# A change to a kernel

A Trainium2 kernel in Tile for eight cores. Each change is traced through the code before it is run; then its result is given, and at the end why.

## The inputs

From the reference program:

~~~python
kernel_name = 'mk_vit_tower_d1_tok_img768_r4_8f8e4e'
~~~

The reference program's inputs, by name, type and shape, before any split over the cores:

~~~text
x: bfloat16 [64, 3, 224, 224]
L0_tok_W: bfloat16 [192, 768]
L0_tok_b: bfloat16 [192]
L0_attn_qkv_w: bfloat16 [576, 192]
L0_attn_proj_w: bfloat16 [192, 192]
L0_attn_proj_b: bfloat16 [192]
L0_attn_rpe_w: bfloat16 [16, 8]
L0_ffn_w_fc_sh: bfloat16 [192, 192]
L0_ffn_w_proj_sh: bfloat16 [192, 192]
L0_ffn_w1: bfloat16 [8, 192, 192]
L0_ffn_w2: bfloat16 [8, 192, 192]
L0_ffn_router_w: bfloat16 [8, 192]
L0_ffn_balance_bias: bfloat16 [8]
~~~

## The kernel

This version passes the check below.

~~~python
from contextlib import ExitStack
import numpy as np
import ml_dtypes
import concourse.bass as bass
from concourse import bass_isa
import concourse.tile as tile
from concourse import mybir
BF = mybir.dt.bfloat16
F32 = mybir.dt.float32
ACT = mybir.ActivationFunctionType
ALU = mybir.AluOpType
AX = mybir.AxisListType
NPBF = ml_dtypes.bfloat16
def input_shard_spec():
    return {"x": (("core_a", "core_b", "hbm"), None, None, None)}
def _buckets():
    al, be, ga = 1.9, 3.8, 15.2
    hgt = 14
    co = np.stack(np.meshgrid(np.arange(hgt), np.arange(hgt), indexing="ij"), -1).reshape(-1, 2).astype(np.float64)
    d = np.round(np.sqrt(((co[:, None] - co[None]) ** 2).sum(-1)))
    li = np.minimum(np.round(al + np.log(np.maximum(d, 1e-9) / al) / np.log(ga / al) * (be - al)), be).astype(np.int64)
    b = np.where(d <= al, np.round(d).astype(np.int64), li)
    return b - b.min()
def _consts():
    bk = _buckets()
    assert bk.max() == 3
    perm = np.array([ph * 14 + pw for pw in range(14) for ph in range(14)])
    bk = bk[perm][:, perm]
    mask = np.zeros((126, 2, 196), np.float32)
    bc = np.zeros((126, 5, 196), np.float32)
    for m in range(3):
        for rm in range(3):
            for ph in range(14):
                p = m * 42 + rm * 14 + ph
                for pw in range(14):
                    if pw % 3 == rm:
                        mask[p, :, pw * 14 + ph] = 1.0
                for b in range(5):
                    pw = 3 * b + rm
                    if pw < 14:
                        bc[p, b] = bk[pw * 14 + ph] == m
    return mask.astype(NPBF), bc.astype(NPBF)
BLK = {0: [(0, 42), (42, 42), (84, 42), (126, 42), (168, 28)], 1: [None, None, (84, 42), (126, 42), (168, 28)]}
JT = [(0, 128), (128, 68)]
CH = [(0, 4), (4, 3)]
SEND = [(0, 4), (4, 2), (6, 1)]
LIMIT = 128
def reserve(busy, t, d):
    k = 0
    while k < len(busy) and busy[k][0] < t + d:
        t = max(t, busy[k][1])
        k += 1
    while k > 0 and busy[k - 1][0] > t:
        k -= 1
    busy.insert(k, (t, t + d))
    del busy[:-40]
    return t
class Plan:
    def __init__(self):
        self.items = []
    def add(self, fn, pe=0.0, post=(), deps=(), prio=0, ring=None, mode="f", nr=1, rel=None):
        it = dict(fn=fn, pe=pe, post=post, deps=[d for d in deps if d is not None], prio=prio, ring=ring, mode=mode, nr=nr, rel=rel, done=None, n=len(self.items))
        self.items.append(it)
        return it
    def run(self, rings, filler=None):
        pe, eng = 0.0, {}
        slots = {k: [0.0] * n for k, n in rings.items()}
        mode = "f"
        left = list(self.items)
        while left:
            best = None
            for it in left:
                if any(d["done"] is None for d in it["deps"]):
                    continue
                st = max([pe] + [d["done"] for d in it["deps"]])
                if it["ring"]:
                    st = max(st, slots[it["ring"]][it["nr"] - 1])
                key = (st if st > pe + 60 else pe, it["prio"], it["n"])
                if best is None or key < best[0]:
                    best = (key, it, st)
            _, it, st = best
            left.remove(it)
            if filler and it["pe"]:
                d = 430 if pe < 5000 else 240
                while st - pe > d + 300:
                    filler()
                    pe += d
            it["fn"]()
            if it["pe"]:
                if filler and not it["ring"] and it["mode"] == "r":
                    filler = None
                if it["mode"] != mode:
                    st += 110
                    mode = it["mode"]
                pe = st + it["pe"]
                t = pe
            else:
                t = st
            free = None
            for k, (e, d) in enumerate(it["post"]):
                t = reserve(eng.setdefault(e, []), t + 130, d) + d
                if it["rel"] == k + 1:
                    free = t
            if free is None:
                free = t
            it["done"] = t + (130 if it["post"] else 0)
            if it["ring"]:
                sl = slots[it["ring"]]
                del sl[:it["nr"]]
                sl += [free + 60] * it["nr"]
        return pe
def kernel(tc, ins, outs):
    nc = tc.nc
    x = ins["x"]
    out = outs[0]
    maskN, bcN = _consts()
    maskD = nc.inline_tensor(maskN.reshape(126, 392), name="maskD")
    bcD = nc.inline_tensor(bcN.reshape(126, 980), name="bcD")
    idD = nc.inline_tensor(np.eye(128, dtype=np.float32).astype(NPBF), name="idD")
    with (
        tc.sbuf_pool(name="const", bufs=1) as cp,
        tc.sbuf_pool(name="big", bufs=1) as bp,
        tc.sbuf_pool(name="work", bufs=2) as wp,
        tc.psum_pool(name="ps_s", bufs=1) as ps_s,
        tc.psum_pool(name="ps_a", bufs=1) as ps_a,
        tc.psum_pool(name="ps_m", bufs=3) as ps_m,
        ExitStack() as ctx,
    ):
        ep_ctx = tc.sbuf_pool(name="early", bufs=1)
        ep = ep_ctx.__enter__()
        LP = {}
        warm = cp.tile([1, 1], F32, name="warm")
        nc.vector.memset(warm[:], 0.0)
        nc.scalar.activation(warm[:], warm[:], ACT.Exp)
        xt = ep.tile([120, 3, 16, 224], BF, name="xt")
        xv = x[:, :, :, :].rearrange("n c (ph py) w -> n ph c (py w)", py=16)
        def load_x_(ns):
            for n in ns:
                r0 = 64 * (n // 4) + 14 * (n % 4)
                nc.sync.dma_start(out=xt[r0:r0 + 14].rearrange("p c a b -> p c (a b)"), in_=xv[n])
        load_x_(range(4))
        ident = cp.tile([128, 128], BF, name="ident")
        nc.gpsimd.dma_start(out=ident[:], in_=idD[:, :])
        W = cp.tile([96, 2, 768], BF, name="W")
        nc.sync.dma_start(out=W[:], in_=ins["L0_tok_W"][:, :].rearrange("(a p) k -> p a k", p=96))
        tokb = cp.tile([128, 192], BF, name="tokb")
        nc.vector.memset(tokb[:], 0.0)
        nc.scalar.dma_start(out=tokb[0:1, :], in_=ins["L0_tok_b"][:].unsqueeze(0))
        one0 = cp.tile([128, 112], BF, name="one0")
        nc.vector.memset(one0[:], 0.0)
        nc.vector.memset(one0[0:1, :], 1.0)
        qkvw = cp.tile([96, 6, 192], BF, name="qkvw")
        nc.sync.dma_start(out=qkvw[:], in_=ins["L0_attn_qkv_w"][:, :].rearrange("(a p) k -> p a k", p=96))
        load_x_(range(4, 8))
        rpe = cp.tile([128, 8], BF, name="rpe")
        nc.vector.memset(rpe[:], 0.0)
        for r in range(4):
            nc.scalar.dma_start(out=rpe[32 * r:32 * r + 16, :], in_=ins["L0_attn_rpe_w"][:, :])
        maskS = cp.tile([126, 2, 196], BF, name="maskS")
        nc.sync.dma_start(out=maskS[:].rearrange("p a b -> p (a b)"), in_=maskD[:, :])
        bcS = cp.tile([126, 5, 196], BF, name="bcS")
        nc.sync.dma_start(out=bcS[:].rearrange("p a b -> p (a b)"), in_=bcD[:, :])
        pw_ = cp.tile([96, 2, 192], BF, name="pw_")
        nc.sync.dma_start(out=pw_[:], in_=ins["L0_attn_proj_w"][:, :].rearrange("(a p) k -> p a k", p=96))
        rw = cp.tile([8, 192], BF, name="rw")
        nc.sync.dma_start(out=rw[:], in_=ins["L0_ffn_router_w"][:, :])
        bb = cp.tile([112, 8], BF, name="bb")
        nc.sync.dma_start(out=bb[:], in_=ins["L0_ffn_balance_bias"][:].unsqueeze(0).to_broadcast([112, 8]))
        w1 = cp.tile([96, 2, 1536], BF, name="w1")
        w1v = ins["L0_ffn_w1"][:, :, :].rearrange("e (a p) h -> p a e h", a=2)
        for a in range(2):
            nc.sync.dma_start(out=w1[:, a].rearrange("p (e h) -> p e h", e=8), in_=w1v[:, a])
        w2 = cp.tile([128, 12, 192], BF, name="w2")
        nc.sync.dma_start(out=w2[:], in_=ins["L0_ffn_w2"][:, :, :].rearrange("e h c -> (e h) c").rearrange("(p k) c -> p k c", k=12))
        wf = cp.tile([96, 2, 192], BF, name="wf")
        nc.sync.dma_start(out=wf[:], in_=ins["L0_ffn_w_fc_sh"][:, :].rearrange("(a p) k -> p a k", a=2))
        wq = cp.tile([96, 2, 192], BF, name="wq")
        nc.sync.dma_start(out=wq[:], in_=ins["L0_ffn_w_proj_sh"][:, :].rearrange("(a p) k -> p a k", a=2))
        ones1 = cp.tile([128, 1], BF, name="ones1")
        nc.vector.memset(ones1[:], 1.0)
        mhalf = cp.tile([112, 1], F32, name="mhalf")
        nc.vector.memset(mhalf[:], -0.5)
        WT = cp.tile([128, 6, 192], BF, name="WT")
        wqk = cp.tile([96, 2, 2, 12, 32], BF, name="wqk")
        nc.vector.memset(wqk[:], 0.0)
        wv = cp.tile([96, 2, 192], BF, name="wv")
        wp_ = cp.tile([97, 2, 192], BF, name="wp_")
        rwT = cp.tile([96, 2, 8], BF, name="rwT")
        rr = cp.tile([128, 3, 42], BF, name="rr")
        nc.sync.dma_start(out=wp_[96:97, 1, :], in_=ins["L0_attn_proj_b"][:].unsqueeze(0))
        zero = cp.tile([128, 512], BF, name="zero")
        nc.vector.memset(zero[:], 0.0)
        wps = ps_s.tile([128, 512], F32, tag="s0", name="wps")
        def warm_pe():
            nc.tensor.matmul(wps[:], lhsT=zero[:, 0:128], rhs=zero[:], start=True, stop=True)
        pl = Plan()
        add = pl.add
        cpy = {"A": nc.scalar.copy, "V": nc.vector.tensor_copy, "G": nc.gpsimd.tensor_copy}
        def wt(k):
            def f():
                pt = ps_m.tile([128, 2, 96], BF, tag="mm", name="pt")
                for a in range(2):
                    nc.tensor.transpose(pt[:, a, :], W[:, a, k * 128:(k + 1) * 128], ident[0:96, 0:96])
                cpy["A" if k % 2 else "V"](WT[:, k, :], pt[:].rearrange("p a b -> p (a b)"))
            return f
        load_x = add(lambda: None, post=[("dma", 6800)])
        load_x2 = add(lambda: None, post=[("dma4", 12800)])
        load_q = add(lambda: None, post=[("dma2", 9300)])
        load_w = add(lambda: None, post=[("dma3", 8200)])
        WTi = [add(wt(k), pe=160, post=[("A" if k % 2 else "V", 260)], ring="mm", prio=-2, deps=[load_w]) for k in range(6)]
        def qkvprep(a):
            def f():
                pt = ps_m.tile([96, 2, 96], BF, tag="mm", name="pt2")
                for s in range(2):
                    nc.tensor.transpose(pt[:, s, :], qkvw[:, a, s * 96:(s + 1) * 96], ident[0:96, 0:96])
                if a < 4:
                  with tc.issue_after(H["last", "V"].ins):
                    dst = wqk[:, :, a // 2, (a % 2) * 6:(a % 2) * 6 + 6, 0:16]
                    src = pt[:].rearrange("p s (h d) -> p s h d", d=16)
                    if a < 2:
                        nc.vector.tensor_scalar_mul(dst, src, 0.25)
                    else:
                        nc.vector.tensor_copy(dst, src)
                else:
                    nc.scalar.copy(wv[:, :, (a - 4) * 96:(a - 3) * 96], pt[:])
            return f
        def rrprep():
            with tc.issue_after(H["last", "G"].ins):
                nc.gpsimd.tensor_tensor(
                    rr[:], rpe[:, 0:3].unsqueeze(2).to_broadcast([128, 3, 42]),
                    rpe[:, 3:4].unsqueeze(2).to_broadcast([128, 3, 42]), ALU.subtract,
                )
        def projprep(a):
            def f():
                pt = ps_m.tile([96, 2, 96], BF, tag="mm", name="pt3")
                for s in range(2):
                    nc.tensor.transpose(pt[:, s, :], pw_[:, a, s * 96:(s + 1) * 96], ident[0:96, 0:96])
                nc.vector.tensor_copy(wp_[0:96, :, a * 96:(a + 1) * 96], pt[:])
            return f
        def rwprep():
            pt = ps_m.tile([96, 2, 8], BF, tag="mm", name="pt4")
            for s in range(2):
                nc.tensor.transpose(pt[:, s, :], rw[:, s * 96:(s + 1) * 96], ident[0:8, 0:8])
            nc.vector.tensor_copy(rwT[:], pt[:])
        pT = [ep.tile([128, 6, 7, 2, 56], BF, name="pT%d" % f) for f in range(2)]
        xr = ep.tile([120, 3, 14, 16, 16], BF, name="xr")
        def ln(src, hn, stat_src=None):
            st = wp.tile([112, 6], F32, tag="st", name="st", bufs=4)
            mv = wp.tile([112, 2], F32, tag="mv", name="mv", bufs=4)
            rs = wp.tile([112, 1], F32, tag="rs", name="rs", bufs=4)
            nc.vector.bn_stats(st[:], src if stat_src is None else stat_src)
            nc.vector.bn_aggr(mv[:], st[:])
            nc.vector.tensor_scalar_add(mv[:, 1:2], mv[:, 1:2], 1e-5)
            nc.gpsimd.tensor_tensor(rs[:], mv[:, 1:2], mhalf[:], ALU.pow)
            nc.vector.tensor_scalar(hn[:], src, mv[:, 0:1], rs[:], op0=ALU.subtract, op1=ALU.mult)
        LNP = [("V", 270), ("V", 280), ("V", 180), ("G", 250), ("V", 270)]
        H = {}
        QKVW, RR = [], []
        def build_a(hf, prio):
            b0 = 64 * hf
            copies, PT = {}, []
            for c in range(3):
                for g in range(2):
                    e = "VAVGAV"[c * 2 + g] if hf == 0 else "GVGAGG"[c * 2 + g]
                    def cf(c=c, g=g, e=e):
                        src = xt[b0:b0 + 56, c, :, g * 112:g * 112 + 112].rearrange("p y (w q) -> p w y q", q=16)
                        H["last", e] = cpy[e](xr[b0:b0 + 56, c, 7 * g:7 * g + 7], src)
                    copies[c, g] = add(cf, post=[(e, {"V": 1000, "A": 1600, "G": 1650}[e])], deps=[load_x] if hf == 0 else [load_x2] if e == "G" else [load_x2, H[0]["embeds"][-1]], prio=prio - 3)
            for c in range(3):
                for g in range(2):
                    for u in range(2):
                        e = "A" if u == 0 else "V"
                        def tf(c=c, g=g, u=u, e=e):
                            pt = ps_m.tile([128, 7, 56], BF, tag="mm", name="ptp")
                            for w in range(7):
                                nc.tensor.transpose(
                                    pt[:, w, :],
                                    xr[b0:b0 + 56, c, g * 7 + w, u * 8:u * 8 + 8, :].rearrange("p a b -> p (a b)"),
                                    ident[b0:b0 + 56, b0:b0 + 56],
                                )
                            cpy[e](pT[hf][:, c * 2 + u, :, g, :], pt[:])
                        PT.append(add(tf, pe=330, post=[(e, 430)], deps=[copies[c, g], H[0]["first"] if hf else None], ring="mm", prio=prio, mode="x"))
            if hf == 0:
                QKVW[:] = [add(qkvprep(a), pe=120, post=[("V" if a < 4 else "A", 280)], ring="mm", prio=prio + 0.5, deps=[load_q] + PT) for a in range(6)]
                RR.append(add(rrprep, post=[("G", 300)], prio=prio + 0.5, deps=[load_q] + PT))
            h = bp.tile([112, 7, 192], F32, tag="h%d" % hf, name="h")
            hT = bp.tile([97, 2, 4, 14, 14], BF, tag="hT%d" % hf, name="hT")
            HT = []
            for t in range(7):
                box = {}
                def ef(t=t, box=box):
                    pm = ps_m.tile([112, 192], F32, tag="mm", name="pm")
                    for k in range(6):
                        nc.tensor.matmul(
                            pm[:], lhsT=pT[hf][:, k, t].rearrange("p g a -> p (g a)"), rhs=WT[:, k, :],
                            start=(k == 0), stop=False,
                        )
                    nc.tensor.matmul(pm[:], lhsT=one0[:], rhs=tokb[:], start=False, stop=True)
                    nc.scalar.copy(h[:, t, :], pm[:])
                    box["hn"] = wp.tile([112, 192], BF, tag="hn%d" % hf, name="hn", bufs=7)
                    ln(h[:, t, :], box["hn"], pm[:])
                em = add(ef, pe=650, post=LNP[1:], rel=1, deps=PT + WTi, ring="mm", prio=prio + 1)
                def hf_(t=t, box=box):
                    pt = ps_m.tile([96, 2, 112], BF, tag="mm", name="pth")
                    for s in range(2):
                        nc.tensor.transpose(pt[:, s, :], box["hn"][:, s * 96:(s + 1) * 96], ident[0:112, 0:112])
                    for half in range(2):
                        nc.scalar.copy(
                            hT[0:96, :, :, 7 * half + t, :],
                            pt[:, :, 56 * half:56 * half + 56].rearrange("p s (i a) -> p s i a", i=4),
                        )
                HT.append(add(hf_, pe=130, post=[("A", 150), ("A", 150)], deps=[em], ring="mm", prio=prio))
            hTf = hT[0:96].rearrange("p s i a b -> p s (i a b)")
            qT = bp.tile([128, 3, 784], BF, tag="qT%d" % hf, name="qT")
            kT = bp.tile([128, 3, 784], BF, tag="kT%d" % hf, name="kT")
            QKV = {}
            V = bp.tile([128, 4, 2, 12, 17], BF, tag="V%d" % hf, name="v")
            nc.gpsimd.memset(V[:, :, :, :, 16:17].rearrange("p a b h d -> p (a b h) d"), 1.0)
            for n in range(2):
                ns = slice(n * 392, n * 392 + 392)
                for m in range(3):
                    for qk, dst in ((0, qT), (1, kT)):
                        def qf(n=n, ns=ns, m=m, qk=qk, dst=dst):
                            pm = ps_m.tile([128, 392], F32, tag="mm", name="pmq")
                            for s in range(2):
                                nc.tensor.matmul(
                                    pm[:], lhsT=wqk[:, s, qk, 4 * m:4 * m + 4, :].rearrange("p a b -> p (a b)"),
                                    rhs=hTf[:, s, ns], start=(s == 0), stop=(s == 1),
                                )
                            cpy["A" if qk == 0 else "V"](dst[:, m, ns], pm[:])
                        QKV[n, m, qk] = add(qf, pe=400, post=[("A", 390) if qk == 0 else ("V", 480)], deps=HT + QKVW, ring="mm", prio=prio + (0 if n == 0 else 1.2))
                for i in (2 * n, 2 * n + 1):
                    for jt, (j0, jn) in enumerate(JT):
                        def vf(i=i, jt=jt, j0=j0, jn=jn):
                            pm = ps_m.tile([128, 192], F32, tag="mm", name="pmv")
                            js = slice(i * 196 + j0, i * 196 + j0 + jn)
                            for s in range(2):
                                nc.tensor.matmul(pm[0:jn], lhsT=hTf[:, s, js], rhs=wv[:, s, :], start=(s == 0), stop=(s == 1))
                            nc.scalar.copy(V[0:jn, i, jt, :, 0:16], pm[0:jn].rearrange("p (h d) -> p h d", d=16))
                        QKV[i, jt] = add(vf, pe=210, post=[("A", 220)], deps=HT + QKVW, ring="mm", prio=prio + (0.5 if n == 0 else 1.4))
            aN = bp.tile([128, 2, 4, 192], BF, tag="aN%d" % hf, name="aN")
            H[hf] = dict(h=h, qT=qT, kT=kT, V=V, aN=aN, QKV=QKV, embeds=HT, first=QKV[0, 1])
        def build_attn(hf, prio):
            qT, kT, V, aN, QKV = (H[hf][k] for k in ("qT", "kT", "V", "aN", "QKV"))
            units = []
            for pr in range(2):
                a, b = 2 * pr, 2 * pr + 1
                units += [[(a, 0), (a, 1)], [(b, 0), (b, 1)], [(a, 2), (b, 2)]]
            D = {}
            rzA = bp.tile([128, 2, 6, 2, 4], F32, tag="rz%d" % hf, name="rz")
            nc.gpsimd.memset(rzA[:], 1.0)
            def lrep(u, rs_):
                if u not in D:
                    D[u] = wp.tile([126, 4, 2, 196], BF, tag="D", name="D")
                for r in rs_:
                    pl_ = ps_m.tile([128, 2, 196], F32, tag="mm", name="pl")
                    for s, (i, m) in enumerate(units[u]):
                        nc.tensor.matmul(
                            pl_[0:126, s, :], lhsT=rr[32 * r:32 * r + 32].rearrange("p a b -> p (a b)"),
                            rhs=qT[32 * r:32 * r + 32, m, i * 196:i * 196 + 196], start=True, stop=True,
                        )
                    nc.vector.tensor_tensor(D[u][:, r], pl_[0:126], maskS[:], ALU.mult)
            def av_(u, P):
                av = ps_a.tile([128, 2, 2, 4, 17], F32, tag="av", name="av")
                for s, (i, m) in enumerate(units[u]):
                    for r in range(4):
                        hd = 4 * m + r
                        for it, (i0, n_) in enumerate(JT):
                            for jt, (j0, jn) in enumerate(JT):
                                nc.tensor.matmul(
                                    av[0:n_, it, s, r, :], lhsT=P[jt][0:jn, r, s, i0:i0 + n_],
                                    rhs=V[0:jn, i, jt, hd, :], start=(jt == 0), stop=(jt == 1),
                                )
                (i0_, m0), (i1_, m1) = units[u]
                for it, (_, n_) in enumerate(JT):
                    rz = rzA[:, it, u]
                    nc.vector.reciprocal(rz[0:n_], av[0:n_, it, :, :, 16])
                    if i0_ == i1_:
                        dst = aN[0:n_, it, i0_, 64 * m0:64 * m0 + 128].rearrange("p (s r d) -> p s r d", s=2, d=16)
                    else:
                        dst = aN[0:n_, it, i0_:i1_ + 1, 64 * m0:64 * m0 + 64].rearrange("p s (r d) -> p s r d", d=16)
                    nc.vector.tensor_tensor(
                        dst, av[0:n_, it, :, :, 0:16], rz[0:n_].unsqueeze(3).to_broadcast([n_, 2, 4, 16]), ALU.mult,
                    )
            def qk_(u, jt, S):
                j0, jn = JT[jt]
                for r in range(4):
                    S.append(ps_s.tile([128, 2, 196], F32, tag="s%d" % r, name="S"))
                for s, (i, m) in enumerate(units[u]):
                    for r in range(4):
                        nc.tensor.matmul(
                            S[r][0:jn, s, :], lhsT=kT[32 * r:32 * r + 32, m, i * 196 + j0:i * 196 + j0 + jn],
                            rhs=qT[32 * r:32 * r + 32, m, i * 196:i * 196 + 196],
                            start=(s == 0), stop=False, skip_group_check=True,
                        )
            def be_(u, jt, S, P):
                j0, jn = JT[jt]
                Pj = wp.tile([128, 4, 2, 196], BF, tag="P%d" % jt, name="P")
                blks = [(bi, bk) for bi, bk in enumerate(BLK[jt]) if bk]
                for r in range(4):
                    for bi, (b0, bn) in blks:
                        nc.tensor.matmul(
                            S[r][0:jn, :, b0:b0 + bn], lhsT=bcS[:, bi, j0:j0 + jn],
                            rhs=D[u][:, r, :, b0:b0 + bn], start=False, stop=(bi == 4), skip_group_check=True,
                        )
                    nc.scalar.activation(Pj[0:jn, r], S[r][0:jn], ACT.Exp)
                P[jt] = Pj
            def need(u, kinds):
                d = []
                for i, m in units[u]:
                    if "qk" in kinds:
                        d += [QKV[i // 2, m, 0], QKV[i // 2, m, 1]]
                    if "q" in kinds:
                        d += [QKV[i // 2, m, 0]]
                    if "v" in kinds:
                        d += [QKV[i, 0], QKV[i, 1]]
                return d
            nu = len(units)
            L = {}
            def add_l(u, rs_, deps, pr):
                L[u, rs_] = add(lambda: lrep(u, rs_), pe=230, post=[("V", 480), ("V", 480)], deps=deps + RR, ring="mm", nr=2, prio=pr, mode="r")
            AVI = list(H[0]["AVI"]) if hf else []
            npre = len(AVI)
            add_l(0, (0, 1), need(0, "q") + [H[0]["lastq"] if hf else None], prio)
            add_l(0, (2, 3), need(0, "q") + [L[0, (0, 1)]], prio)
            prev_be = H[0].get("be") if hf else None
            for u in range(nu):
                P = {}
                bes = []
                for jt in range(2):
                    S = []
                    q_ = add(lambda u=u, jt=jt, S=S: qk_(u, jt, S), pe=230, deps=need(u, ["qk"]) + [prev_be], prio=prio + u * 0.01, mode="r")
                    H[hf]["lastq"] = q_
                    if u + 1 < nu:
                        add_l(u + 1, (0, 1) if jt == 0 else (2, 3), need(u + 1, "q") + [q_], prio + u * 0.01)
                    nb = 5 if jt == 0 else 3
                    prev_be = add(
                        lambda u=u, jt=jt, S=S, P=P: be_(u, jt, S, P), pe=4 * nb * 43,
                        post=[("A", 380)] * 2 if jt == 0 else [("A", 380)] * 3, deps=[q_, L[u, (0, 1)], L[u, (2, 3)]] + (AVI[npre + u - 2:npre + u - 1] if npre + u >= 2 else []), prio=prio + u * 0.01,
                    )
                    bes.append(prev_be)
                AVI.append(add(lambda u=u, P=P: av_(u, P), pe=1000, post=[("V", 600)], deps=bes + need(u, "v") + AVI[-1:], prio=prio + u * 0.01 + 0.005))
            flag = {}
            def check():
                ok = wp.tile([128, 96], F32, tag="ok", name="ok", bufs=1)
                okp = wp.tile([128, 1], BF, tag="okp", name="okp", bufs=1)
                rzf = rzA[:].rearrange("p a b c d -> p (a b c d)")
                nc.vector.tensor_scalar(ok[:], rzf, 1e-25, None, op0=ALU.is_ge)
                nc.vector.scalar_tensor_tensor(ok[:], rzf, 1e15, ok[:], ALU.is_le, ALU.mult)
                nc.vector.tensor_reduce(okp[:], ok[:], AX.X, ALU.min)
                flag["p"] = okp
            def count():
                pc = ps_m.tile([128, 1], F32, tag="mm", name="pc")
                nc.tensor.matmul(pc[0:1, :], lhsT=flag["p"][:], rhs=ones1[:], start=True, stop=True)
                fl = bp.tile([1, 1], mybir.dt.int32, tag="fl%d" % hf, name="fl")
                nc.vector.tensor_copy(fl[:], pc[0:1, :])
                flag["t"] = fl
            def redo():
                v = nc.values_load(flag["t"][0:1, 0:1], min_val=0, max_val=128)
                with tc.If(v < LIMIT, preferred_fallthrough_block=False):
                    with tc.For_i(0, 4) as i:
                        with tc.For_i(0, 3) as m:
                            redo_one(i, m)
            def redo_one(i, m):
                Df = wp.tile([126, 4, 196], BF, tag="Df", name="Df", bufs=1)
                P = [wp.tile([128, 4, 196], BF, tag="Pf%d" % jt, name="Pf", bufs=1) for jt in range(2)]
                qf = wp.tile([128, 196], BF, tag="qf", name="qf", bufs=1)
                kf = wp.tile([128, 196], BF, tag="kf", name="kf", bufs=1)
                nc.vector.tensor_copy(qf[:], qT[:].rearrange("p m i -> p (m i)")[:, bass.ds(m * 784 + i * 196, 196)])
                nc.vector.tensor_copy(kf[:], kT[:].rearrange("p m i -> p (m i)")[:, bass.ds(m * 784 + i * 196, 196)])
                for r in range(4):
                    pl_ = ps_m.tile([128, 196], F32, tag="mm", name="plf")
                    nc.tensor.matmul(
                        pl_[0:126], lhsT=rr[32 * r:32 * r + 32].rearrange("p a b -> p (a b)"),
                        rhs=qf[32 * r:32 * r + 32, :], start=True, stop=True,
                    )
                    nc.vector.tensor_tensor(Df[:, r], pl_[0:126], maskS[:, 0], ALU.mult)
                for r in range(4):
                    T = [wp.tile([128, 196], F32, tag="T%d" % jt, name="T", bufs=1) for jt in range(2)]
                    M = wp.tile([128, 196], F32, tag="M", name="M", bufs=1)
                    nc.vector.memset(T[1][:], -3.0e38)
                    for jt, (j0, jn) in enumerate(JT):
                        S = ps_m.tile([128, 196], F32, tag="mm", name="Sf")
                        nc.tensor.matmul(
                            S[0:jn], lhsT=kf[32 * r:32 * r + 32, j0:j0 + jn],
                            rhs=qf[32 * r:32 * r + 32, :],
                            start=True, stop=False, skip_group_check=True,
                        )
                        for bi, bk in enumerate(BLK[jt]):
                            if bk:
                                nc.tensor.matmul(
                                    S[0:jn, bk[0]:bk[0] + bk[1]], lhsT=bcS[:, bi, j0:j0 + jn],
                                    rhs=Df[:, r, bk[0]:bk[0] + bk[1]], start=False, stop=(bi == 4), skip_group_check=True,
                                )
                        nc.vector.tensor_copy(T[jt][0:jn], S[0:jn])
                    nc.vector.tensor_tensor(M[:], T[0][:], T[1][:], ALU.max)
                    nc.gpsimd.partition_all_reduce(M[:], M[:], 128, bass_isa.ReduceOp.max)
                    for jt, (j0, jn) in enumerate(JT):
                        nc.vector.tensor_tensor(T[jt][0:jn], T[jt][0:jn], M[0:jn], ALU.subtract)
                        nc.scalar.activation(P[jt][0:jn, r], T[jt][0:jn], ACT.Exp)
                av = ps_m.tile([128, 2, 4, 17], F32, tag="mm", name="avf")
                rz = wp.tile([128, 2, 4], F32, tag="rzf", name="rzf", bufs=1)
                for r in range(4):
                    for it, (i0, n_) in enumerate(JT):
                        for jt, (j0, jn) in enumerate(JT):
                            nc.tensor.matmul(
                                av[0:n_, it, r, :], lhsT=P[jt][0:jn, r, i0:i0 + n_],
                                rhs=V[0:jn].rearrange("p i j h d -> p (i j h d)")[:, bass.ds(i * 408 + m * 68 + (jt * 204 + r * 17), 17)],
                                start=(jt == 0), stop=(jt == 1),
                            )
                for it, (_, n_) in enumerate(JT):
                    nc.vector.reciprocal(rz[0:n_, it], av[0:n_, it, :, 16])
                    nc.vector.tensor_tensor(
                        aN[0:n_, it].rearrange("p i c -> p (i c)")[:, bass.ds(i * 192 + m * 64, 64)].rearrange("p (r d) -> p r d", d=16),
                        av[0:n_, it, :, 0:16], rz[0:n_, it].unsqueeze(2).to_broadcast([n_, 4, 16]), ALU.mult,
                    )
            CK = add(check, post=[("V", 120), ("V", 170), ("V", 170), ("x%d" % hf, 500)], deps=AVI[npre:], prio=prio + 1)
            CN = add(count, pe=30, post=[("V", 100), ("x%d" % hf, 900)], deps=[CK], ring="mm", rel=1, prio=prio + 1)
            H[hf]["AV"] = [add(redo, pe=400, deps=[CN], prio=prio + 1.5)]
            AVI.extend([H[hf]["AV"][0]])
            H[hf]["be"] = prev_be
            H[hf]["AVI"] = AVI[:-1]
        def build_moe(hf, prio, mprio, gate):
            h, aN, AVI = H[hf]["h"], H[hf]["aN"], H[hf]["AV"]
            st_ = {}
            def begin():
                st_["aT"] = bp.tile([97, 2, 7, 2, 4, 14], BF, tag="hT%d" % hf, name="aT")
                nc.gpsimd.memset(st_["aT"][96:97, 1], 1.0)
                st_["h2"] = bp.tile([112, 7, 192], F32, tag="h2%d" % hf, name="h2")
                st_["xT"] = bp.tile([96, 2, 784], BF, tag="xT%d" % hf, name="xT")
            B = add(begin, deps=gate, prio=prio - 1)
            AT = []
            for i in range(4):
                def af(i=i):
                    pt = ps_m.tile([96, 2, 196], BF, tag="mm", name="pta")
                    for it, (i0, n_) in enumerate(JT):
                        for s in range(2):
                            nc.tensor.transpose(pt[:, s, i0:i0 + n_], aN[0:n_, it, i, s * 96:(s + 1) * 96], ident[0:n_, 0:n_])
                    for s in range(2):
                        (nc.scalar.copy if s == 0 else nc.vector.tensor_copy)(
                            st_["aT"][0:96, s, :, :, i, :].rearrange("p t g a -> p g t a"),
                            pt[:, s].rearrange("p (g t a) -> p g t a", g=2, t=7),
                        )
                AT.append(add(af, pe=260, post=[("V", 270)], deps=[B, AVI[0]], ring="mm", prio=prio))
            XT = []
            for t in range(7):
                box = {}
                def pf(t=t, box=box):
                    aT, h2 = st_["aT"], st_["h2"]
                    pm = ps_m.tile([112, 192], F32, tag="mm", name="pmp")
                    nc.tensor.matmul(pm[:], lhsT=aT[0:96, 0, t].rearrange("p g i a -> p (g i a)"), rhs=wp_[0:96, 0, :], start=True, stop=False)
                    nc.tensor.matmul(pm[:], lhsT=aT[:, 1, t].rearrange("p g i a -> p (g i a)"), rhs=wp_[:, 1, :], start=False, stop=True)
                    nc.vector.tensor_tensor(h2[:, t, :], pm[:], h[:, t, :], ALU.add)
                    box["xn"] = wp.tile([112, 192], BF, tag="hn%d" % hf, name="xn", bufs=7)
                    ln(h2[:, t, :], box["xn"])
                pi = add(pf, pe=230, post=LNP, rel=1, deps=AT + PW, ring="mm", prio=prio)
                def xf(t=t, box=box):
                    pt = ps_m.tile([96, 2, 112], BF, tag="mm", name="ptx")
                    for s in range(2):
                        nc.tensor.transpose(pt[:, s, :], box["xn"][:, s * 96:(s + 1) * 96], ident[0:112, 0:112])
                    nc.scalar.copy(st_["xT"][:, :, t * 112:(t + 1) * 112], pt[:])
                XT.append(add(xf, pe=130, post=[("A", 240)], deps=[pi], ring="mm", prio=prio))
            def rt(name, shape=(112, 7, 8), dt=F32):
                return wp.tile(list(shape), dt, tag="rt" + name, name=name)
            def bc8(t_):
                return t_.to_broadcast([112, 7, 8])
            def router():
                xT = st_["xT"]
                lg = ps_m.tile([112, 7, 8], F32, tag="mm", name="lg")
                for t in range(7):
                    for s in range(2):
                        nc.tensor.matmul(lg[:, t, :], lhsT=xT[:, s, t * 112:(t + 1) * 112], rhs=rwT[:, s, :], start=(s == 0), stop=(s == 1))
                sc = rt("sc")
                nc.scalar.activation(sc[:], lg[:], ACT.Exp, scale=-1.0)
                nc.vector.tensor_scalar_add(sc[:], sc[:], 1.0)
                nc.vector.reciprocal(sc[:], sc[:])
                sel = rt("sel")
                nc.vector.tensor_tensor(sel[:], sc[:], bb[:].unsqueeze(1).to_broadcast([112, 7, 8]), ALU.add)
                top = rt("top")
                for t in range(7):
                    nc.vector.max(top[:, t, :], sel[:, t, :])
                nc.vector.memset(top[:, :, 2:8], 3.0e38)
                rest = rt("rest")
                for t in range(7):
                    nc.vector.match_replace(rest[:, t, :], top[:, t, :], sel[:, t, :], -3.0e38)
                comb = rt("comb")
                nc.vector.tensor_tensor(comb[:], rest[:], sel[:], ALU.not_equal)
                nc.vector.tensor_tensor(comb[:], comb[:], sc[:], ALU.mult)
                tw = rt("tw", (112, 7, 1))
                nc.vector.tensor_reduce(tw[:], comb[:], AX.X, ALU.add)
                nc.vector.tensor_scalar_add(tw[:], tw[:], 1e-20)
                nc.vector.reciprocal(tw[:], tw[:])
                cw = rt("cw")
                nc.vector.tensor_tensor(cw[:], comb[:], bc8(tw[:]), ALU.mult)
                ce = wp.tile([112, 56, 16], BF, tag="ce", name="ce", bufs=2)
                nc.gpsimd.tensor_copy(ce[:], cw[:].rearrange("p t e -> p (t e)").unsqueeze(2).to_broadcast([112, 56, 16]))
                st_["ce"] = ce
            R = add(router, pe=500, post=[("A", 150), ("V", 3600), ("G", 900)], rel=1, deps=XT + PW, ring="mm", prio=prio)
            def cbt():
                cev = st_["ce"][:].rearrange("p (t e) r -> p t (e r)", t=7)
                st_["cb"] = LP["lp"].tile([128, 784], BF, tag="cb", name="cb", bufs=2)
                pt = ps_m.tile([128, 7, 112], BF, tag="mm", name="ptc")
                for t in range(7):
                    nc.tensor.transpose(pt[:, t, :], cev[:, t, :], ident[0:112, 0:112])
                nc.scalar.copy(st_["cb"][:], pt[:].rearrange("p a b -> p (a b)"))
            CB = add(cbt, pe=430, post=[("A", 720)], deps=[R, SWAP], ring="mm", prio=prio)
            for ci, (g0, gn) in enumerate(CH):
                w = gn * 112
                ns = slice(g0 * 112, g0 * 112 + w)
                pr = mprio + ci * 0.1
                cst = {}
                def mb(cst=cst, ci=ci, gn=gn):
                    cst["hS"] = LP["lp"].tile([128, 14, gn * 112], BF, tag="hS%d" % ci, name="hS")
                    cst["yo"] = bp.tile([112, gn, 192], BF, tag="yo%d%d" % (hf, ci), name="yo")
                MB = add(mb, deps=XT[g0:g0 + gn] + [SWAP] + LP.get("UP", []) + LP.get(("DN", ci), []), prio=pr)
                groups = [(12, 13)] + [(2 * k, 2 * k + 1) for k in range(6)]
                UP, SC = [], []
                for gi, grp in enumerate(groups):
                    mm_ = 96 if gi == 0 else 128
                    prs = []
                    for j, slot in enumerate(grp):
                        def uf(j=j, slot=slot, gi=gi, mm_=mm_, w=w, ns=ns, cst=cst):
                            xT = st_["xT"]
                            pm = ps_m.tile([128, 448], F32, tag="mm", name="pmu")
                            for s in range(2):
                                lhsT = wf[:, s, j * 96:(j + 1) * 96] if gi == 0 else w1[:, s, slot::12]
                                nc.tensor.matmul(pm[0:mm_, 0:w], lhsT=lhsT, rhs=xT[:, s, ns], start=(s == 0), stop=(s == 1))
                            nc.scalar.activation(cst["hS"][0:mm_, slot, 0:w], pm[0:mm_, 0:w], ACT.Relu)
                        prs.append(add(uf, pe=w + 20, post=[("A", w * 0.84 + 60)], deps=[MB], ring="mm", prio=pr))
                    se = "G" if gi in (0, 3, 5) else "V"
                    def qf2(grp=grp, mm_=mm_, w=w, cst=cst, se=se):
                        hv = cst["hS"][0:mm_, grp[0]:grp[1] + 1, 0:w]
                        (nc.gpsimd if se == "G" else nc.vector).tensor_tensor(hv, hv, hv, ALU.mult)
                    UP.append(add(qf2, post=[(se, w * (3.3 if se == "G" else 1.06) + 60)], deps=prs, prio=pr))
                    if gi:
                        def cf2(grp=grp, w=w, ns=ns, cst=cst):
                            hv = cst["hS"][:, grp[0]:grp[1] + 1, 0:w]
                            nc.vector.tensor_tensor(hv, hv, st_["cb"][:, ns].unsqueeze(1).to_broadcast([128, 2, w]), ALU.mult)
                        SC.append(add(cf2, post=[("V", w * 1.06 + 60)], deps=[UP[-1], CB], prio=pr))
                LP["UP"] = UP
                DN = []
                for t in range(g0, g0 + gn):
                    def df(t=t, g0=g0, cst=cst):
                        hS = cst["hS"]
                        ts = slice((t - g0) * 112, (t - g0 + 1) * 112)
                        pm = ps_m.tile([112, 192], F32, tag="mm", name="pmy")
                        for j in range(2):
                            nc.tensor.matmul(pm[:], lhsT=hS[0:96, 12 + j, ts], rhs=wq[:, j, :], start=(j == 0), stop=False)
                        for k in range(12):
                            nc.tensor.matmul(pm[:], lhsT=hS[:, k, ts], rhs=w2[:, k, :], start=False, stop=(k == 11))
                        nc.vector.tensor_tensor(cst["yo"][:, t - g0, :], pm[:], st_["h2"][:, t, :], ALU.add)
                    DN.append(add(df, pe=1400, post=[("V", 270)], deps=UP + SC, ring="mm", prio=pr + 0.05))
                LP["DN", ci] = DN
                for si, (p0, pn) in enumerate(SEND):
                    if not g0 <= p0 < g0 + gn:
                        continue
                    def sf(p0=p0, pn=pn, g0=g0, cst=cst, si=si):
                        cc, evs = LP["cc"]
                        ev = evs[hf, si]
                        k = hf * len(SEND) + si
                        yf = cst["yo"][:, p0 - g0:p0 - g0 + pn].rearrange("p t c -> p (t c)")
                        cc.remote_dma_broadcast_einops(ev[:], yf, remote_sem=cc.sems[k], repeat="R p f -> S p R f")
                        cc.wait_inc(cc.sems[k], 16, acquire=[ev[:]])
                        ov = out[:, :, :].rearrange("(r f i) (a g t) c -> f g (i a) r (t c)", r=8, f=2, a=14, g=2)
                        for half in range(2):
                            nc.sync.dma_start(out=ov[hf, half, :, :, p0 * 192:(p0 + pn) * 192], in_=ev[56 * half:56 * half + 56])
                    LP["SF"] = [add(sf, deps=[OPEN] + DN[p0 - g0:p0 - g0 + pn] + LP.get("SF", []), prio=mprio - 50)]
        build_a(0, 0)
        build_a(1, 20)
        build_attn(0, 10)
        PW = [add(projprep(a), pe=120, post=[("V", 280)], ring="mm", prio=25, deps=H[1]["embeds"]) for a in range(2)]
        PW.append(add(rwprep, pe=80, post=[("V", 100)], ring="mm", prio=25, deps=H[1]["embeds"]))
        def swap():
            ep_ctx.__exit__(None, None, None)
            LP["lp"] = ctx.enter_context(tc.sbuf_pool(name="late", bufs=1, reuse_waits="tile"))
        SWAP = add(swap, deps=H[1]["embeds"], prio=-100)
        build_attn(1, 30)
        def open_cc():
            evs = {
                (f, si): LP["lp"].tile([112, 8, pn * 192], BF, tag="ev%d%d" % (f, si), name="ev")
                for f in range(2) for si, (_, pn) in enumerate(SEND)
            }
            cc = ctx.enter_context(
                tc.collective(replica_groups=[list(range(8))], shared_outs=[e[:] for e in evs.values()], sems=2 * len(SEND))
            )
            LP["cc"] = cc, evs
        OPEN = add(open_cc, deps=[SWAP, H[1]["AV"][0]], prio=-100)
        build_moe(0, 40, 50, H[0]["AV"])
        build_moe(1, 35, 60, H[1]["AV"])
        with tc.manual_schedule(engines={mybir.EngineType.PE}):
            est = pl.run({"mm": 3}, warm_pe)
            print("EST", est)
~~~

## The check

Each version is built for the chip and then run in the instruction-level simulator with its race detector on. The run must end, and the outputs must be finite and agree with the reference within bounds. A version can fail by a data race, a semaphore race, a deadlock, NaN or inf, wrong values, a read of memory that it has not written, or a refusal by the build. The simulator fills memory that was never written with NaN and refuses most reads of bytes that still belong to an earlier tile. Tile gives a tile its slot at its first write; tiles of one tag take their slots in the order in which the code first writes them, while other ready work may be reordered; a deadlock over slots is found when the kernel is built.

## Change 1, to the kernel above

~~~diff
--- before.py
+++ after.py
@@ -2,7 +2,7 @@
 import numpy as np
 import ml_dtypes
 import concourse.bass as bass
-from concourse import bass_isa
+from concourse import bass_isa, libnrt
 import concourse.tile as tile
 from concourse import mybir
 BF = mybir.dt.bfloat16
@@ -611,7 +611,6 @@
                 cst = {}
                 def mb(cst=cst, ci=ci, gn=gn):
                     cst["hS"] = LP["lp"].tile([128, 14, gn * 112], BF, tag="hS%d" % ci, name="hS")
-                    cst["yo"] = bp.tile([112, gn, 192], BF, tag="yo%d%d" % (hf, ci), name="yo")
                 MB = add(mb, deps=XT[g0:g0 + gn] + [SWAP] + LP.get("UP", []) + LP.get(("DN", ci), []), prio=pr)
                 groups = [(12, 13)] + [(2 * k, 2 * k + 1) for k in range(6)]
                 UP, SC = [], []
@@ -648,22 +647,35 @@
                             nc.tensor.matmul(pm[:], lhsT=hS[0:96, 12 + j, ts], rhs=wq[:, j, :], start=(j == 0), stop=False)
                         for k in range(12):
                             nc.tensor.matmul(pm[:], lhsT=hS[:, k, ts], rhs=w2[:, k, :], start=False, stop=(k == 11))
-                        nc.vector.tensor_tensor(cst["yo"][:, t - g0, :], pm[:], st_["h2"][:, t, :], ALU.add)
+                        si, o = next((si, t - p0) for si, (p0, pn) in enumerate(SEND) if p0 <= t < p0 + pn)
+                        yo = LP["ev"][hf, si][:, 0, o * 192:(o + 1) * 192]
+                        nc.vector.tensor_tensor(yo, pm[:], st_["h2"][:, t, :], ALU.add)
                     DN.append(add(df, pe=1400, post=[("V", 270)], deps=UP + SC, ring="mm", prio=pr + 0.05))
                 LP["DN", ci] = DN
                 for si, (p0, pn) in enumerate(SEND):
                     if not g0 <= p0 < g0 + gn:
                         continue
                     def sf(p0=p0, pn=pn, g0=g0, cst=cst, si=si):
-                        cc, evs = LP["cc"]
-                        ev = evs[hf, si]
-                        k = hf * len(SEND) + si
-                        yf = cst["yo"][:, p0 - g0:p0 - g0 + pn].rearrange("p t c -> p (t c)")
-                        cc.remote_dma_broadcast_einops(ev[:], yf, remote_sem=cc.sems[k], repeat="R p f -> S p R f")
-                        cc.wait_inc(cc.sems[k], 16, acquire=[ev[:]])
+                        cc, ev, k = LP["cc"], LP["ev"][hf, si], hf * len(SEND) + si
                         ov = out[:, :, :].rearrange("(r f i) (a g t) c -> f g (i a) r (t c)", r=8, f=2, a=14, g=2)
-                        for half in range(2):
-                            nc.sync.dma_start(out=ov[hf, half, :, :, p0 * 192:(p0 + pn) * 192], in_=ev[56 * half:56 * half + 56])
+                        for arm in tc.SwitchCoreId([mybir.EngineType.Pool, mybir.EngineType.SP], n=128):
+                            rank = arm.logical % 8
+                            cores = [
+                                libnrt.logical_to_physical_core_id(arm.logical - rank + q) for q in range(8)
+                            ]
+                            masks = [libnrt.get_dma_mask_from_physical(c, cores[0]) for c in cores]
+                            if rank:
+                                to = libnrt.PhysicalAddress.from_phys(cores[0])
+                                cc.remote_dma(
+                                    ev[:, rank], ev[:, 0], remote_sem=cc.sems[k], pid=to.pnc, routing_id=to.rid,
+                                    dma_engine_mask=masks[rank],
+                                )
+                            else:
+                                if k == 0:
+                                    cc.wait_entry_barrier(synchronizes=[ev[:, 1:8]])
+                                cc.wait_inc(cc.sems[k], sum(m.bit_count() for m in masks[1:]), acquire=[ev[:]])
+                                for half in range(2):
+                                    nc.sync.dma_start(out=ov[hf, half, :, :, p0 * 192:(p0 + pn) * 192], in_=ev[56 * half:56 * half + 56])
                     LP["SF"] = [add(sf, deps=[OPEN] + DN[p0 - g0:p0 - g0 + pn] + LP.get("SF", []), prio=mprio - 50)]
         build_a(0, 0)
         build_a(1, 20)
@@ -673,17 +685,17 @@
         def swap():
             ep_ctx.__exit__(None, None, None)
             LP["lp"] = ctx.enter_context(tc.sbuf_pool(name="late", bufs=1, reuse_waits="tile"))
+            LP["ev"] = {
+                (f, si): LP["lp"].tile([112, 8, pn * 192], BF, tag="ev%d%d" % (f, si), name="ev")
+                for f in range(2) for si, (_, pn) in enumerate(SEND)
+            }
         SWAP = add(swap, deps=H[1]["embeds"], prio=-100)
         build_attn(1, 30)
         def open_cc():
-            evs = {
-                (f, si): LP["lp"].tile([112, 8, pn * 192], BF, tag="ev%d%d" % (f, si), name="ev")
-                for f in range(2) for si, (_, pn) in enumerate(SEND)
-            }
             cc = ctx.enter_context(
-                tc.collective(replica_groups=[list(range(8))], shared_outs=[e[:] for e in evs.values()], sems=2 * len(SEND))
+                tc.collective(replica_groups=[list(range(8))], shared_outs=[e[:] for e in LP["ev"].values()], sems=2 * len(SEND))
             )
-            LP["cc"] = cc, evs
+            LP["cc"] = cc
         OPEN = add(open_cc, deps=[SWAP, H[1]["AV"][0]], prio=-100)
         build_moe(0, 40, 50, H[0]["AV"])
         build_moe(1, 35, 60, H[1]["AV"])
~~~

### Trace

1. The diff, hunk by hunk.
 - Import: adds `libnrt`.
 - `mb`: drops the four `yo` tiles from `bp`.
 - `df`: the down-projection result now lands in `LP["ev"][hf, si][:, 0, o*192:(o+1)*192]`.
 - `sf`: the broadcast becomes a `tc.SwitchCoreId` over Pool and SP with 128 arms. Ranks 1 to 7 send `ev[:, 0]` to `ev[:, rank]` of `cores[0]`. Rank 0 waits and stores.
 - `swap`: allocates the six `ev` tiles.
 - `open_cc`: shares those tiles and stores only `cc`.

2. Who defines `LP["ev"]` before `df` reads it? `df` runs after `UP + SC`, those run after `MB`, and `MB` depends on `[SWAP]`. `swap` sets the dictionary after opening the late pool. The name exists in time.

3. Indices in `df`.
 - t=0: SEND (0,4), si=0, o=0, columns 0:192.
 - t=3: si=0, o=3, columns 576:768, the end of a 4*192 = 768 tile.
 - t=4: si=1, o=0. t=5: si=1, o=1, columns 192:384 of 384.
 - t=6: si=2, o=0, columns 0:192 of 192.

 The generator has its own scope for `si` and `p0`, so nothing leaks from it. `hf` is the argument of `build_moe`. Every column of slot 0 is written exactly once.

4. Operand legality: VectorE reads `pm` from PSUM and `h2` from SBUF, and writes bf16 to SBUF. One tensor input comes from PSUM, which the Trainium skill's PSUM page allows. The output partitions are 0:112 in dim 0, with a contiguous run of 192 in the free dimension.

5. Space: `yo` took (4+3)*192*2 = 2688 bytes per half, 5376 in all, and that is freed. The `ev` tiles keep shape, tags and pool; they are only created earlier. No growth.

6. Could the earlier creation of `ev` give a slot deadlock? Each tag `ev%d%d` has one tile and one buffer, so no tile waits for a sibling. The early pool is closed after `H[1]["embeds"]`, and no later item reads `xt`, `xr` or `pT`: the attention and MoE parts use `qT`, `kT`, `V`, `h`. A first write by `df` has only those finished readers to wait for.

7. Can a local write to `ev[:, 0]` meet a remote write? Remote destinations are `ev[:, rank]` with rank 1 to 7, so slot 0 receives none. For pn=4, slot 0 is bytes 0:1536 of each partition and slot 1 starts at byte 1536. The writes are disjoint, whether `df` falls before or after `open_cc`.

8. Is the send ordered after its producer? `sf` depends on `DN[p0 - g0:p0 - g0 + pn]`. For si=1, g0=4 and p0=4 give DN[0:2], which is t=4,5; for si=2, DN[2:3], which is t=6. The source `ev[:, 0]` is a tracked tile, so the read carries a dependency on the VectorE writes. Nothing rewrites it later, so a late read at the sender is harmless.

9. Semaphore counts. Each k = hf*3+si has its own semaphore, 0 to 5, out of `sems=2 * len(SEND)` = 6. Rank 0 waits for `sum(m.bit_count() for m in masks[1:])`; a sender on rank q passes `masks[q]`, built from the same physical pair. If each engine named by a mask posts one increment, the wait is met only by the full set. The old wait of 16 covered eight senders including the core itself; the new sum covers seven, and rank 0 makes no copy to itself. The Trainium skill's DMA page warns that only the full count means all data landed, and that DMAs in flight should not share a count ambiguously. Here the total over seven senders is required and no semaphore is reused, so an intermediate value passes nothing. How `remote_dma` counts per engine is not in the printed lines.

10. Does a sender start before rank 0's `ev` bytes are free? The printed lines give an explicit `cc.wait_entry_barrier(synchronizes=[ev[:, 1:8]])` only to rank 0, at k=0. Sender arms rely on whatever `remote_dma` does inside an open collective; that line is not printed. The old broadcast had no explicit barrier either, so some built-in wait plausibly exists, and rank 0, which never sends, takes its own explicitly. This stays open.

11. Later rounds on rank 0: k=1 to 5 have no barrier call, only `wait_inc(..., acquire=[ev[:]])`. Each names its own tile, and all six tiles are in `shared_outs`. The first arm in the chain is k=0, since `LP["SF"]` links si 0,1,2 of hf 0 and then hf 1. The barrier thus comes before every later round.

12. Does rank 0 read anything unwritten? The store reads `ev[56*half:56*half+56]` over all eight slots: slot 0 from `df`, slots 1 to 7 from the senders, acquired in full. Other ranks read only slot 0. The `r` axis of `ov` matches slot = rank, with rank 0 in slot 0, the same order as the old `R`.

13. Deadlock: senders wait on nothing from rank 0 except entry. Rank 0 waits for sends that depend on local work only. Waits on rank 0's Pool or SP delay its own squares or stores but hold up no sender. No cycle appears.

14. Outputs on ranks 1 to 7: the `dma_start` to `ov` now sits only in the `else` arm, so seven cores never write `out`. If `out` is collected from every core, that memory stays NaN. The printed text shows sharding for `x` only and no output rule. The passing code wrote the full result on all cores, which is compatible with either reading, so this is the largest open point.

15. Core numbering: for logical 9, rank = 1 and `arm.logical - rank` = 8, so the cores are 8 to 15; for logical 127, rank 7, base 120. On this kernel's eight cores only arms 0 to 7 run. The target is group core 0 in each.

16. Weighing. Indices, slots and ordering close on the printed lines. What remains is the unwritten `out` on seven cores, the unseen barrier inside `remote_dma` and its count per engine. The riskiest new access is the remote write into `ev[:, rank]` on rank 0, closed on the reading side by `cc.wait_inc(cc.sems[k], sum(...), acquire=[ev[:]])`. The forecast is a narrow pass; a failure would most likely be NaN in an output that seven cores leave unwritten.

Verdict before the run: it passes the check (chance of passing: 58 in 100).

### Result

The version passed the check.

## Why change 1 passed

A near version read memory that it had not written, or went out of bounds:

~~~text
concourse.bass_interp.WorkerFailure: Worker process crashed during simulation: 4 (exit code 1)
Worker 4 raised RuntimeError: Attempt to read data for sbuf tensor ev_1598 (id: 123) accessed memory that's potentially conflicting with
- xt_118 (line 135, id: 7)
~~~

From that version to this one:

~~~diff
--- before.py
+++ after.py
@@ -658,5 +658,6 @@
                     def sf(p0=p0, pn=pn, g0=g0, cst=cst, si=si):
                         cc, ev, k = LP["cc"], LP["ev"][hf, si], hf * len(SEND) + si
-                        for arm in tc.SwitchCoreId([mybir.EngineType.Pool], n=128):
+                        ov = out[:, :, :].rearrange("(r f i) (a g t) c -> f g (i a) r (t c)", r=8, f=2, a=14, g=2)
+                        for arm in tc.SwitchCoreId([mybir.EngineType.Pool, mybir.EngineType.SP], n=128):
                             rank = arm.logical % 8
                             cores = [
@@ -674,7 +675,6 @@
                                     cc.wait_entry_barrier(synchronizes=[ev[:, 1:8]])
                                 cc.wait_inc(cc.sems[k], sum(m.bit_count() for m in masks[1:]), acquire=[ev[:]])
-                        ov = out[:, :, :].rearrange("(r f i) (a g t) c -> f g (i a) r (t c)", r=8, f=2, a=14, g=2)
-                        for half in range(2):
-                            nc.sync.dma_start(out=ov[hf, half, :, :, p0 * 192:(p0 + pn) * 192], in_=ev[56 * half:56 * half + 56])
+                                for half in range(2):
+                                    nc.sync.dma_start(out=ov[hf, half, :, :, p0 * 192:(p0 + pn) * 192], in_=ev[56 * half:56 * half + 56])
                     LP["SF"] = [add(sf, deps=[OPEN] + DN[p0 - g0:p0 - g0 + pn] + LP.get("SF", []), prio=mprio - 50)]
         build_a(0, 0)
~~~

The easiest place to break is the store, which reads all eight slots of `ev`. A core of rank 1 to 7 writes only slot 0, in `df`; remote sends go only to `cores[0]`, so its slots 1 to 7 never receive anything and still lie over the early pool's freed bytes. Here both `nc.sync.dma_start` calls stand in the `else` arm, which only rank 0 takes; the other arms read just `ev[:, 0]`.

On rank 0 all slots are filled: slot 0 by `df`, slots 1 to 7 by seven senders. `cc.wait_inc(..., acquire=[ev[:]])` holds no engine but makes the later reads of `ev` wait for the summed count.

The near version had the stores after the switch, so every core read the whole tile. Its message says worker 4 read `ev_1598` over bytes conflicting with `xt_118`, and the only reads of `ev` on that core are its send of slot 0, which `df` wrote in full, and that store. A count padded at the join would not supply data.

The deciding rule is the check's refusal to read bytes of an earlier tile, stated in the check and shown by the message. In the passing kernel before the change the broadcast filled all eight slots on every core, which protected the same stores. The chip was not run.

The trace in hindsight. The forecast was right. Step 12 decided it with "Other ranks read only slot 0", though step 16 named the remote write as the riskiest access instead. Step 13 is too wide about the squares in "Waits on rank 0's Pool or SP delay its own squares or stores": `wait_inc` here executes nothing and holds no engine; the later reads of `ev` wait, so the stores wait and the squares do not wait for it. Recounted figures hold: 5376 bytes freed, slot 1 at byte 1536, base 120 for logical 127. The pass settles step 14's doubt: stores by rank 0 alone satisfy this check. It also leaves no race reported for step 10, which rested on the unprinted inside of `remote_dma`, as step 9's count per engine did.

To carry over. When an all-to-all broadcast becomes a gather to one core, check for each rank which slots of the receive tile are filled, and that any read of the whole tile sits in the arm of the core that receives them.
